# MoE combine reworked: contiguous expert-output stores, a final gather by slot, and gating moved after the gather

A Trainium2 kernel in raw Bass, reviewed for correctness before it was run.

## The reference

~~~python
import numpy as np
import jax
import jax.numpy as jnp
def _softmax(x, axis=-1):
    return jax.nn.softmax(x, axis=axis)
def _gelu(x):
    return jax.nn.gelu(x, approximate=True)
def _silu(x):
    return jax.nn.silu(x)
def _sigmoid(x):
    return jax.nn.sigmoid(x)
def _layernorm(x, axis=-1, eps=1e-05):
    m = jnp.mean(x, axis=axis, keepdims=True)
    v = jnp.var(x, axis=axis, keepdims=True)
    return (x - m) / jnp.sqrt(v + eps)
def _scatter_add(tgt, idx, src, axis=0):
    return tgt.at[idx].add(src)
def _segment_sum(src, seg, n):
    return jax.ops.segment_sum(src, seg, n)
kernel_name = 'mk_audio_tower_d1_tok_audfeat256_r4_9af0e5'
def setup_inputs(seed: int=0):
    np.random.seed(seed)
    _w = jnp.asarray
    def _rec_inputs():
        import jax
        import jax.numpy as jnp
        _rk = jax.random.key(seed)
        x = -5.07413e-05 + 0.999912 * jax.random.normal(jax.random.fold_in(_rk, 1), (128, 125, 64), jnp.float32)
        return x
    x = _rec_inputs()
    def _L0_tok_setup():
        import jax, jax.numpy as jnp
        from jax import lax
        import numpy as np
        B, T, C, K, STRIDE = (16, 4000, 64, 5, 2)
        EPS = 0.001
        key = jax.random.key(seed)
        k0, k1, k2, k3 = jax.random.split(key, 4)
        x = jax.random.normal(k0, (B, T, C), dtype=jnp.float32)
        w = jax.random.normal(k1, (K, 1, C), dtype=jnp.float32) * 0.1
        b = jax.random.normal(k2, (C,), dtype=jnp.float32) * 0.01
        gamma = jnp.ones((C,), dtype=jnp.float32)
        beta = jnp.zeros((C,), dtype=jnp.float32)
        alpha = jnp.full((C,), 0.25, dtype=jnp.float32) + 0.01 * jax.random.normal(k3, (C,), dtype=jnp.float32)
        return {'x': x, 'w': w, 'b': b, 'gamma': gamma, 'beta': beta, 'alpha': alpha}
    _L0_tok_all = _L0_tok_setup()
    _L0_tok_in = {k: v for k, v in _L0_tok_all.items() if k in ('w', 'b', 'gamma', 'beta', 'alpha')}
    del _L0_tok_all
    def _L0_attn_setup():
        import jax, jax.numpy as jnp
        import numpy as np
        def phi_1(z):
            eps = 1e-12
            mask = jnp.abs(z) < eps
            z_safe = jnp.where(mask, eps, z)
            return jnp.where(mask, 1.0, jnp.expm1(z_safe) / z_safe)
        key = jax.random.key(seed)
        ks = jax.random.split(key, 4)
        B, L, Dm, N = (4, 512, 64, 16)
        u = jax.random.normal(ks[0], (B, L, Dm), dtype=jnp.float32)
        A_log = jnp.log(jnp.arange(1, N + 1, dtype=jnp.float32) * 0.1)
        D_param = jnp.ones((Dm,), jnp.float32)
        scale = jnp.ones((Dm,), jnp.float32)
        W_dt = jax.random.normal(ks[1], (Dm, Dm), dtype=jnp.float32) * 0.02
        b_dt = jnp.zeros((Dm,), jnp.float32)
        W_B = jax.random.normal(ks[2], (N, Dm), dtype=jnp.float32) * 0.02
        b_B = jnp.zeros((N,), jnp.float32)
        W_C = jax.random.normal(ks[3], (N, Dm), dtype=jnp.float32) * 0.02
        b_C = jnp.zeros((N,), jnp.float32)
        return dict(u=u, A_log=A_log, D_param=D_param, scale=scale, W_dt=W_dt, b_dt=b_dt, W_B=W_B, b_B=b_B, W_C=W_C, b_C=b_C)
    _L0_attn_all = _L0_attn_setup()
    _L0_attn_in = {k: v for k, v in _L0_attn_all.items() if k in ('A_log', 'D_param', 'scale', 'W_dt', 'b_dt', 'W_B', 'b_B', 'W_C', 'b_C')}
    del _L0_attn_all
    def _L0_ffn_setup():
        import jax, jax.numpy as jnp
        import numpy as np
        D_IN, D_HID, D_OUT = (64, 128, 64)
        N_EXPERTS, TOP_K = (64, 2)
        B, S = (8, 1024)
        key = jax.random.key(seed)
        ks = jax.random.split(key, 8)
        scale_in = 1.0 / np.sqrt(D_IN)
        scale_hid = 1.0 / np.sqrt(D_HID)
        return {'x': jax.random.normal(ks[0], (B, S, D_IN), dtype=jnp.float32), 'Wr': jax.random.uniform(ks[1], (D_IN, N_EXPERTS), jnp.float32, -scale_in, scale_in), 'br': jax.random.uniform(ks[2], (N_EXPERTS,), jnp.float32, -scale_in, scale_in), 'W1': jax.random.uniform(ks[3], (N_EXPERTS, D_IN, D_HID), jnp.float32, -scale_in, scale_in), 'b1': jax.random.uniform(ks[4], (N_EXPERTS, D_HID), jnp.float32, -scale_in, scale_in), 'W2': jax.random.uniform(ks[5], (N_EXPERTS, D_HID, D_OUT), jnp.float32, -scale_hid, scale_hid), 'b2': jax.random.uniform(ks[6], (N_EXPERTS, D_OUT), jnp.float32, -scale_hid, scale_hid)}
    _L0_ffn_all = _L0_ffn_setup()
    _L0_ffn_in = {k: v for k, v in _L0_ffn_all.items() if k in ('Wr', 'br', 'W1', 'b1', 'W2', 'b2')}
    del _L0_ffn_all
    return {'x': x, 'L0_tok_w': _L0_tok_in['w'], 'L0_tok_b': _L0_tok_in['b'], 'L0_tok_gamma': _L0_tok_in['gamma'], 'L0_tok_beta': _L0_tok_in['beta'], 'L0_tok_alpha': _L0_tok_in['alpha'], 'L0_attn_A_log': _L0_attn_in['A_log'], 'L0_attn_D_param': _L0_attn_in['D_param'], 'L0_attn_scale': _L0_attn_in['scale'], 'L0_attn_W_dt': _L0_attn_in['W_dt'], 'L0_attn_b_dt': _L0_attn_in['b_dt'], 'L0_attn_W_B': _L0_attn_in['W_B'], 'L0_attn_b_B': _L0_attn_in['b_B'], 'L0_attn_W_C': _L0_attn_in['W_C'], 'L0_attn_b_C': _L0_attn_in['b_C'], 'L0_ffn_Wr': _L0_ffn_in['Wr'], 'L0_ffn_br': _L0_ffn_in['br'], 'L0_ffn_W1': _L0_ffn_in['W1'], 'L0_ffn_b1': _L0_ffn_in['b1'], 'L0_ffn_W2': _L0_ffn_in['W2'], 'L0_ffn_b2': _L0_ffn_in['b2']}
def reference(x, L0_tok_w, L0_tok_b, L0_tok_gamma, L0_tok_beta, L0_tok_alpha, L0_attn_A_log, L0_attn_D_param, L0_attn_scale, L0_attn_W_dt, L0_attn_b_dt, L0_attn_W_B, L0_attn_b_B, L0_attn_W_C, L0_attn_b_C, L0_ffn_Wr, L0_ffn_br, L0_ffn_W1, L0_ffn_b1, L0_ffn_W2, L0_ffn_b2):
    import jax
    import jax.numpy as jnp
    def _L0_tok_ref(x, w, b, gamma, beta, alpha):
        import jax, jax.numpy as jnp
        from jax import lax
        import numpy as np
        B, T, C, K, STRIDE = (16, 4000, 64, 5, 2)
        EPS = 0.001
        y = lax.conv_general_dilated(x, w, window_strides=(STRIDE,), padding='SAME', dimension_numbers=('NWC', 'WIO', 'NWC'), feature_group_count=C) + b
        mean = jnp.mean(y, axis=(1, 2), keepdims=True)
        var = jnp.var(y, axis=(1, 2), keepdims=True)
        yn = (y - mean) * lax.rsqrt(var + EPS) * gamma + beta
        return jnp.where(yn > 0, yn, alpha * yn)
    def _L0_attn_ref(u, A_log, D_param, scale, W_dt, b_dt, W_B, b_B, W_C, b_C):
        import jax, jax.numpy as jnp
        import numpy as np
        def phi_1(z):
            eps = 1e-12
            mask = jnp.abs(z) < eps
            z_safe = jnp.where(mask, eps, z)
            return jnp.where(mask, 1.0, jnp.expm1(z_safe) / z_safe)
        B, L, Dm = u.shape
        N = A_log.shape[0]
        dt_input = u @ W_dt.T + b_dt
        B_vec = u @ W_B.T + b_B
        C_vec = u @ W_C.T + b_C
        dt = jax.nn.softplus(dt_input)
        A = -jnp.exp(A_log)
        dtA = dt[..., None] * A
        dA = jnp.exp(dtA)
        b = phi_1(dtA) * B_vec[:, :, None, :] * u[..., None]
        a_t = jnp.moveaxis(dA, 1, 0)
        b_t = jnp.moveaxis(b, 1, 0)
        h0 = jnp.zeros((B, Dm, N), u.dtype)
        def step(h, ab):
            a, bb = ab
            h = a * h + bb
            return (h, h)
        _, h_traj = jax.lax.scan(step, h0, (a_t, b_t))
        h_traj = jnp.moveaxis(h_traj, 0, 1)
        h_contrib = jnp.einsum('bln,bldn->bld', C_vec, h_traj)
        y_raw = h_contrib + D_param * u
        return y_raw * scale
    def _L0_ffn_ref(x, Wr, br, W1, b1, W2, b2):
        import jax, jax.numpy as jnp
        import numpy as np
        D_IN, D_HID, D_OUT = (64, 128, 64)
        N_EXPERTS, TOP_K = (64, 2)
        B, S = (8, 1024)
        Bx, Sx, D = x.shape
        xf = x.reshape(-1, D)
        T = xf.shape[0]
        E = Wr.shape[1]
        logits = xf @ Wr + br
        topk_logits, topk_idx = jax.lax.top_k(logits, TOP_K)
        gates = jax.nn.softmax(topk_logits, axis=1)
        combine = jnp.zeros((T, E), xf.dtype).at[jnp.arange(T)[:, None], topk_idx].add(gates)
        out = jnp.zeros((T, W2.shape[-1]), xf.dtype)
        for e in range(E):
            h = jax.nn.relu(xf @ W1[e] + b1[e])
            y = h @ W2[e] + b2[e]
            out = out + combine[:, e:e + 1] * y
        return out.reshape(Bx, Sx, -1)
    h = _L0_tok_ref(x, L0_tok_w, L0_tok_b, L0_tok_gamma, L0_tok_beta, L0_tok_alpha)
    h = h + _L0_attn_ref(_layernorm(h, axis=-1), L0_attn_A_log, L0_attn_D_param, L0_attn_scale, L0_attn_W_dt, L0_attn_b_dt, L0_attn_W_B, L0_attn_b_B, L0_attn_W_C, L0_attn_b_C)
    h = h + _L0_ffn_ref(_layernorm(h, axis=-1), L0_ffn_Wr, L0_ffn_br, L0_ffn_W1, L0_ffn_b1, L0_ffn_W2, L0_ffn_b2)
    return h
_drawn_inputs = setup_inputs
def setup_inputs(seed=0):
    import zlib
    import numpy as np
    out = dict(_drawn_inputs(seed))
    spreads = {'L0_tok_gamma': (1.0, 0.2),
     'L0_tok_beta': (0.0, 0.1),
     'L0_attn_D_param': (1.0, 0.2),
     'L0_attn_scale': (1.0, 0.2),
     'L0_attn_b_dt': (0.0, 0.8),
     'L0_attn_b_B': (0.0, 0.1),
     'L0_attn_b_C': (0.0, 0.1)}
    factors = {'L0_tok_alpha': 2.847, 'L0_attn_W_dt': 7.581, 'L0_ffn_b1': 5.021, 'L0_ffn_b2': 2.835}
    for name, (base, spread) in spreads.items():
        noise = np.random.default_rng([zlib.crc32(name.encode()), seed]).standard_normal(out[name].shape)
        drawn = base * np.exp(spread * noise) if base else spread * noise
        out[name] = jnp.asarray(drawn.astype(out[name].dtype))
    for name, factor in factors.items():
        out[name] = (out[name] * factor).astype(out[name].dtype)
    return out
~~~

## The kernel before

This version passed the check below.

Parts that the change does not touch are left out, as marked.

~~~python
from contextlib import ExitStack
import concourse.bass as bass
from concourse import mybir
F32 = mybir.dt.float32
I32 = mybir.dt.int32
U32 = mybir.dt.uint32
ALU = mybir.AluOpType
ACT = mybir.ActivationFunctionType
ET = mybir.EngineType
AX_X = mybir.AxisListType.X
P = 128
T_IN = 125
C = 64
TAPS = 5
L = 63
GL = 7
NG = L // GL
CHUNKS = 3
GPC = NG // CHUNKS
CL = GL * GPC
N = 16
S = L + 1
DC = 16
NDC = C // DC
U = DC * S
BANK = 512
E = 64
HID = 128
TOK = P * L
PAIRS = 2 * TOK
ROW = 68
TILES = PAIRS // P + E - 1
TPG = 3
GROUPS = TILES // TPG
NOWHERE = 99999.0
EPS_GN = 0.001
EPS_LN = 1e-05
DT_MIN = 1e-19
DT_RESTART = 1e18
NPROJ = C + 2 * N
DVE_HC = (1, 4, 6, 9, 12, 15)
NV = len(DVE_HC)
NPL = N - NV
H_CR, HCV_CR, HCP_CR, ADD_CR, G_CR, H2_CR = 4, 1, 1, 2, 1, 1
RING = 6
WRING = 4
YRING = 4
WROW = HID + 2 * C
def dve_upto(k):
    return sum(j in DVE_HC for j in range(k + 1)) - sum(j + N in DVE_HC for j in range(k + 1, 0))
def pool_upto(k):
    return k + 1 - dve_upto(k)
class Chain:
    def __init__(self, eng, sem, at=0):
        self.eng, self.sem, self.at = eng, sem, at
    def link(self, ins):
        ins.then_inc(self.sem, 1)
        self.at = self.at + 1
        self.eng.wait_ge(self.sem, self.at)
def build(nc, x, w, b, gamma, beta, alpha, A_log, D_param, scale, W_dt, b_dt, W_B, b_B, W_C, b_C,
          Wr, br, W1, b1, W2, b2, out):
    sorted_rows = nc.dram_tensor("sorted_rows", (TILES * P, ROW), F32, kind="Internal").ap()
    expert_out = nc.dram_tensor("expert_out", (PAIRS, C), F32, kind="Internal").ap()
    packed = nc.dram_tensor("packed", (E, P, WROW), F32, kind="Internal").ap()
    with ExitStack() as ctx:
        def sb(name, shape, dt=F32):
            return ctx.enter_context(nc.sbuf_tensor(name, shape, dt))
        def sem(name):
            return ctx.enter_context(nc.semaphore(name))
        XPAIRS = L + 2
        x_w1 = sb("x_w1", [P, XPAIRS * P])
        hg = sb("hg", [P, L, C])
        xp1 = sb("xp1", [P, L, ROW])
        dt_xp2 = sb("dt_xp2", [P, L * ROW])
        xt = sb("xt", [P, XPAIRS * P])
        us_lg = sb("us_lg", [P, C * S])
        bc = sb("bc", [P, 2 * N, S])
        w_ring = sb("w_ring", [P, 4, U])
# ... lines 79 to 91 left out
        eps = sb("eps", [P, 3])
        stats = sb("stats", [P, NG, 6])
        gn = sb("gn", [P, 4])
        ln_s = sb("ln_s", [P, 4, CL])
        pad_rows = sb("pad_rows", [P, TPG, ROW])
        mx = sb("mx", [P, L, 8])
        mi = sb("mi", [P, L, 8], U32)
        top = sb("top", [P, 7, L])
        iota_e = sb("iota_e", [P, E])
        iota_e_i = sb("iota_e_i", [P, E], I32)
        small = sb("small", [P, 10, E])
        small_i = sb("small_i", [P, E], I32)
        slot_i = sb("slot_i", [P, 2, L], I32)
        tile_no_i = sb("tile_no_i", [P, 2], I32)
        tile_no = sb("tile_no", [P, 2])
        tile_e = sb("tile_e", [P, 2])
        te = sb("te", [1, 2 * P], I32)
        out_idx = sb("out_idx", [P, YRING, TPG], I32)
        uT = xt[0:C + 1, 0:3 * GL * P].rearrange("p (k n) -> p k n", k=3)
        dt = dt_xp2[:, 0:C * S]
        xp2 = dt_xp2[:, :].rearrange("p (l r) -> p l r", r=ROW)
        tmp = xt[:, 0:C * S]
        up = xt[:, C * S:2 * C * S]
        us3 = us_lg[:, :].rearrange("p (d s) -> p d s", s=S)
        logits = us_lg[:, 0:L * E].rearrange("p (l e) -> p l e", e=E)
        hh_flat = hh_ring[:, :, :].rearrange("p k n -> p (k n)")
        gtmp = hh_flat[:, 0:CL * C].rearrange("p (l d) -> p l d", d=C)
        mask1 = hh_flat[:, 0:E * L].rearrange("p (e l) -> p e l", l=L)
        mask2 = xt[:, C * S:C * S + E * L].rearrange("p (e l) -> p e l", l=L)
        w_flat = w_ring[:, :, :].rearrange("p k n -> p (k n)")
        cen = w_flat[:, 0:2 * CL * C].rearrange("p (k l d) -> p k l d", k=2, d=C)
        sq = w_flat[:, 2 * CL * C:3 * CL * C].rearrange("p (l d) -> p l d", d=C)
        rank = xt[:, 0:E * L]
        rank3 = rank.rearrange("p (e l) -> p e l", l=L)
        w_in = x_w1[:, 0:WRING * TPG * WROW].rearrange("p (k t n) -> p k t n", k=WRING, n=WROW)
        o = 0
        rows_in = us_lg[:, 0:RING * TPG * ROW].rearrange("p (k t r) -> p k t r", k=RING, r=ROW)
        o += RING * TPG * ROW
        xT_e = us_lg[0:C + 1, o:o + 2 * TPG * P].rearrange("p (k n) -> p k n", k=2)
        o += 2 * TPG * P
        hT_e = us_lg[:, o:o + 2 * TPG * P].rearrange("p (k n) -> p k n", k=2)
        o += 2 * TPG * P
        y_e = us_lg[:, o:o + YRING * TPG * C].rearrange("p (k t d) -> p k t d", k=YRING, d=C)
        y1 = xt[:, 0:L * C].rearrange("p (l d) -> p l d", d=C)
        y2 = xt[:, L * C:2 * L * C].rearrange("p (l d) -> p l d", d=C)
        ps = ctx.enter_context(nc.psum_tensor("ps", [P, 8, BANK], F32))
# ... lines 138 to 194 left out
        s_eexp = sem("s_eexp")
        s_gate = sem("s_gate")
        s_xp2 = sem("s_xp2")
        s_cnt = sem("s_cnt")
        s_tot = sem("s_tot")
        s_te = sem("s_te")
        s_teT = sem("s_teT")
        s_tei = sem("s_tei")
        s_slot = sem("s_slot")
        s_disp = sem("s_disp")
        s_rows = [sem(f"s_rows{k}") for k in range(RING)]
        s_win = [sem(f"s_win{k}") for k in range(WRING)]
        s_rT = sem("s_rT")
        s_rTc = sem("s_rTc")
        s_hid = sem("s_hid")
        s_relu = sem("s_relu")
        s_yps = sem("s_yps")
        s_yb = sem("s_yb")
        s_ye = sem("s_ye")
        s_idx = sem("s_idx")
        s_sc = [sem(f"s_sc{k}") for k in range(YRING)]
        s_yl = [sem(f"s_yl{k}") for k in range(CHUNKS)]
        s_fin = sem("s_fin")
        s_out = sem("s_out")
        def h_buf(k):
            return hh_ring[:, k % 2, :].rearrange("p (d s) -> p d s", s=S)
        def hc_buf(k):
            return hh_ring[:, 2 + k % 2, :].rearrange("p (d s) -> p d s", s=S)
        def settle(eng):
            eng.sem_inc(s_settled, 1)
        def experts(engine, g):
            return nc.values_load_multi_w_load_instructions(te[0:1, bass.ds(4 * g, 4)], engines=[engine],
                                                            min_val=0, max_val=E - 1, skip_runtime_bounds_check_because=
                                                            "te is a count of experts, clamped to E - 1")[1]
        block = ctx.enter_context(nc.Block())
        @block.sync
        def _(sp):
            flat = x.rearrange("b t c -> b (t c)")
            cut = [0] + [min((2 * GL * (g + 1) + 2), T_IN) for g in range(NG - 1)] + [T_IN]
            sp.dma_start(wcol[0:C, 0:1], w[4, 0, :].rearrange("(c a) -> c a", a=1)).then_inc(s_wcol, 16)
            for g in range(NG):
                a, z = cut[g] * C, cut[g + 1] * C
                sp.dma_start(x_w1[:, P + a:P + z], flat[:, a:z]).then_inc(s_x[g], 16)
# ... lines 238 to 242 left out
            sp.dma_start(wst[C + N:NPROJ, C:C + 1], b_C.rearrange("(c a) -> c a", a=1)).then_inc(s_wproj, 16)
            for g in range(NG):
                sp.wait_ge(s_x[g], 16)
                sp.sem_inc(s_xready, 1)
            sp.wait_ge(s_pool, 7)
            sp.dma_start(sorted_rows.rearrange("(p k t) r -> p k (t r)", p=P, t=TPG),
                         pad_rows[:, :, :].rearrange("p t r -> p (t r)").unsqueeze(1).broadcast_to(
                             [P, GROUPS, TPG * ROW])).then_inc(s_padw, 16)
            sp.dma_start(wr[0:C, :], Wr).then_inc(s_moew, 16)
            sp.dma_start(wr[C:C + 1, :], br.rearrange("(a e) -> a e", a=1)).then_inc(s_moew, 16)
            sp.dma_start(packed[:, 0:C, 0:HID], W1).then_inc(s_pack, 16)
            sp.dma_start(packed[:, C:C + 1, 0:HID], b1.unsqueeze(1)).then_inc(s_pack, 16)
            sp.dma_start(packed[:, C + 1:P, 0:HID], W1[:, 0:P - C - 1, :]).then_inc(s_pack, 16)
            sp.dma_start(packed[:, :, HID:HID + C], W2).then_inc(s_pack, 16)
            sp.dma_start(packed[:, :, HID + C:WROW], b2.unsqueeze(1).broadcast_to([E, P, C])).then_inc(s_pack, 16)
            def load_weights(g):
                es = experts(ET.SP, g)
                if g >= WRING:
                    sp.wait_ge(s_yps, g - WRING + 1)
                    sp.wait_ge(s_yb, g - WRING + 1)
                for t in range(TPG):
                    sp.dma_start(w_in[:, g % WRING, t, :], packed[bass.ds(es[t], 1), :, :].rearrange("a p n -> (a p) n")
                                 ).then_inc(s_win[g % WRING], 16)
            def load_rows(g):
                if g >= RING:
                    sp.wait_ge(s_rT, g - RING + 1)
                    sp.wait_ge(s_ye, g - RING + 1)
                sp.dma_start(rows_in[:, g % RING], sorted_rows[g * (TPG * P):(g + 1) * (TPG * P), :].rearrange(
                    "(t p) r -> p t r", t=TPG)).then_inc(s_rows[g % RING], 16)
            sp.wait_ge(s_pack, 16 * 5)
            sp.wait_ge(s_tei, 1)
            sp.wait_ge(s_xT, NG)
            for g in range(WRING):
                load_weights(g)
            sp.wait_ge(s_disp, 16 * 2 * L)
            for g in range(RING):
                load_rows(g)
            for g in range(GROUPS):
                if g + WRING < GROUPS:
                    load_weights(g + WRING)
                if g + RING < GROUPS:
                    load_rows(g + RING)
            for k in range(YRING):
                sp.wait_ge(s_sc[k], 16 * TPG * ((GROUPS + YRING - 1 - k) // YRING))
            eo = expert_out.rearrange("(k b l) d -> k b l d", k=2, l=L)
            for c in range(CHUNKS):
                for k, y in enumerate((y1, y2)):
                    sp.dma_start(y[:, c * CL:(c + 1) * CL, :], eo[k, :, c * CL:(c + 1) * CL, :]
                                 ).then_inc(s_yl[c], 16)
            for c in range(CHUNKS):
                sp.wait_ge(s_fin, c + 1)
                sp.dma_start(out[:, c * CL:(c + 1) * CL, :], hg[:, c * CL:(c + 1) * CL, :]
                             ).then_inc(s_out, 16)
            sp.wait_ge(s_out, 16 * CHUNKS)
        @block.gpsimd
        def _(pool):
            ch = Chain(pool, s_pool)
            ch.link(pool.memset(ident[:, :], 0.0))
            ch.link(pool.memset(ident2[:, :], 0.0))
            pool.affine_select(out=ident[:, :], in_=ident[:, :], compare_op=ALU.not_equal, fill=1.0, base=0,
                               pattern=[[-1, P]], channel_multiplier=1).then_inc(s_ident, 1)
            for s in range(2):
                ch.link(pool.affine_select(out=ident2[:, :], in_=ident2[:, :], compare_op=ALU.not_equal,
                                           fill=1.0, base=-C * s, pattern=[[-1, C]], channel_multiplier=1))
            ch.link(pool.memset(pad_rows[:, :, :], 0.0))
            ch.link(pool.memset(pad_rows[:, :, C:C + 1], 1.0))
            ch.link(pool.memset(pad_rows[:, :, C + 1:C + 2], NOWHERE))
            ch.link(pool.memset(ones[:, :], 1.0))
            ch.link(pool.memset(tri[:, :], 1.0))
# ... lines 312 to 314 left out
            pool.iota(tile_no_i[:, :], [[P, 2]], base=0, channel_multiplier=1).then_inc(s_consts, 1)
            pool.iota(slot_i[:, 0, :], [[1, L]], base=0, channel_multiplier=L).then_inc(s_consts, 1)
            pool.iota(slot_i[:, 1, :], [[1, L]], base=TOK, channel_multiplier=L).then_inc(s_consts, 1)
            pool.memset(us3[:, :, 0:1], 0.0).then_inc(s_consts, 1)
            scale_b = vecs[:, 5, :].unsqueeze(2).broadcast_to([P, C, CL])
            pool.wait_ge(s_vecs, 16 * 6)
            for c in range(CHUNKS):
                pool.wait_ge(s_ln, c + 1)
                pool.tensor_tensor(us3[:, :, 1 + c * CL:1 + (c + 1) * CL],
                                   xp1[:, c * CL:(c + 1) * CL, 0:C].rearrange("p l d -> p d l"),
                                   scale_b, ALU.mult).then_inc(s_us, 1)
            up3 = up.rearrange("p (d s) -> p d s", s=S)
            def make_w(c, k):
# ... lines 328 to 331 left out
                pool.tensor_tensor(w_ring[:, k % 4, :].rearrange("p (d s) -> p d s", s=S),
                                   up3[:, bass.ds(c * DC, DC), :],
                                   bc[:, k:k + 1, :].broadcast_to([P, DC, S]), ALU.mult).then_inc(s_w, 1)
            def chunk(c, last):
                pool.wait_ge(s_add, c * (N + 1) + ADD_CR)
                settle(pool)
                pool.tensor_tensor(hh_ring[:, 4, :].rearrange("p (d s) -> p d s", s=S),
                                   us3[:, bass.ds(c * DC, DC), :],
                                   vecs[:, 4, bass.ds(c * DC, DC)].unsqueeze(2).broadcast_to([P, DC, S]),
                                   ALU.mult).then_inc(s_skip, 1)
                for k in range(N):
                    if k + 2 < N:
# ... lines 344 to 346 left out
                    if k not in DVE_HC:
                        pool.wait_ge(s_h, c * N + k + 1 + H_CR)
                        pool.wait_ge(s_add, c * (N + 1) + k + ADD_CR)
                        pool.tensor_tensor(hc_buf(k), h_buf(k),
                                           bc[:, N + k:N + k + 1, :].broadcast_to([P, DC, S]),
                                           ALU.mult).then_inc(s_hcp, 1)
            pool.wait_ge(s_bdiv, 1)
            pool.wait_ge(s_us, CHUNKS)
            make_w(0, 0)
            make_w(0, 1)
            with pool.Fori(0, NDC - 1) as c:
                chunk(c, False)
            chunk(NDC - 1, True)
            pool.wait_ge(s_padw, 16)
            pool.wait_ge(s_gate, 2)
            pool.wait_ge(s_xp2, 1)
            for k, rows in enumerate((xp1, xp2)):
                for l in range(L):
                    if l % CL == 0:
                        pool.wait_ge(s_slot, CHUNKS * k + l // CL + 1)
                    pool.indirect_dma_start(
                        out=sorted_rows, out_offset=bass.IndirectOffsetOnAxis(ap=slot_i[:, k, l:l + 1], axis=0),
                        in_=rows[:, l, :], in_offset=None).then_inc(s_disp, 16)
            for g in range(GROUPS):
                pool.wait_ge(s_idx, g + 1)
                pool.wait_ge(s_ye, g + 1)
                k = g % YRING
                for t in range(TPG):
                    pool.indirect_dma_start(
                        out=expert_out, out_offset=bass.IndirectOffsetOnAxis(ap=out_idx[:, k, t:t + 1], axis=0),
                        in_=y_e[:, k, t, :], in_offset=None, bounds_check=PAIRS - 1, oob_is_err=False
                    ).then_inc(s_sc[k], 16)
        @block.tensor
        def _(pe):
            def x_transposes(g, k):
                pe.wait_ge(s_xready, g + 1)
                t = banks(2 * k, 2)
                for j in range(GL):
                    last = pe.transpose(t[:, j * P:(j + 1) * P],
                                        x_w1[:, (GL * g + 1 + j) * P:(GL * g + 2 + j) * P], ident[:, :])
                last.then_inc(s_xT, 1)
            def conv(g, k):
                o = ps[:, 6 + [0, 1, 0][k], :]
                for j in range(GL + 2):
                    lo, hi = max(j - 2, 0), min(j, GL - 1)
                    m = lo - (j - 2)
                    last = pe.matmul(o[:, lo * C:(hi + 1) * C], xt[:, (GL * g + j) * P:(GL * g + j + 1) * P],
                                     wconv[:, m:m + hi - lo + 1, :],
                                     start=(j == 0), stop=(j == GL + 1), skip_group_check=True)
                last.then_inc(s_conv, 1)
            pe.wait_ge(s_ident, 1)
# ... lines 398 to 400 left out
            pe.wait_ge(s_wconv, 3)
            for g in range(NG):
                k = g % GPC
                if g < NG - 2:
                    if g > 0:
                        pe.wait_ge(s_xTc, g)
                    x_transposes(g + 2, (k + 2) % 3)
                pe.wait_ge(s_xTc, min(g + 2, NG))
                if g > 0:
                    pe.wait_ge(s_y, g)
# ... lines 411 to 413 left out
            pe.wait_ge(s_wcat, 1)
            pe.wait_ge(s_y, NG)
            def project(first, weights, width, pitch, behind, done, copied):
                for c in range(CHUNKS):
# ... lines 418 to 438 left out
            project(0, wcat[:, :], NPROJ, P, GPC, s_proj, s_projc)
            pe.wait_ge(s_projc, NG)
            with pe.Fori(0, NDC) as c:
                pe.wait_ge(s_h2, c + H2_CR)
# ... lines 443 to 471 left out
            def rows_T(g):
                k = g % 2
                pe.wait_ge(s_rows[g % RING], 16 * (g // RING + 1))
                if g >= 2:
                    pe.wait_ge(s_rTc, g - 1)
# ... lines 477 to 480 left out
            def hidden(g):
                k = g % 2
                pe.wait_ge(s_win[g % WRING], 16 * TPG * (g // WRING + 1))
                pe.wait_ge(s_rTc, g + 1)
                if g >= 2:
# ... lines 486 to 490 left out
            def outputs(g):
                k = g % 2
                pe.wait_ge(s_relu, g + 1)
                if g >= 2:
                    pe.wait_ge(s_yb, g - 1)
                for t in range(TPG):
                    last = pe.matmul(ps[:, 4 + k, t * C:(t + 1) * C], hT_e[:, k, t * P:(t + 1) * P],
# ... lines 498 to 509 left out
        def _(act):
# ... lines 511 to 551 left out
            act.activation(a_exp[:, 0, :], a_log[:, :], ACT.Exp).then_inc(s_acols, 1)
            act.wait_ge(s_projc, NG)
            ch = Chain(act, s_act)
            parts = [[v[:, c * U:(c + 1) * U] for v in (tmp, dt, up)] for c in range(NDC)]
# ... lines 556 to 572 left out
            def exps(c, behind):
                for k in range(N):
# ... lines 575 to 582 left out
                    if k == 2 and behind:
                        sum_out(c - 1)
            exps(0, False)
            with act.Fori(1, NDC) as c:
                exps(c, True)
            sum_out(NDC - 1)
            square(CHUNKS)
            deviation(CHUNKS)
            for n in range(CHUNKS + 1, 2 * CHUNKS):
                square(n)
                if n > CHUNKS + 1:
                    uT_copies(n - 2)
                deviation(n)
            uT_copies(2 * CHUNKS - 2)
            uT_copies(2 * CHUNKS - 1)
            act.wait_ge(s_ediff, CHUNKS)
            act.activation(top[:, 1, :], top[:, 0, :], ACT.Exp).then_inc(s_eexp, 1)
            act.activation(xp2[:, :, 0:C + 1], xp1[:, :, 0:C + 1], ACT.Copy).then_inc(s_xp2, 1)
            for g in range(GROUPS):
                act.wait_ge(s_rT, g + 1)
                if g >= 2:
                    act.wait_ge(s_hid, g - 1)
                act.activation(xT_e[:, g % 2, :], ps[0:C + 1, g % 2, 0:TPG * P], ACT.Copy).then_inc(s_rTc, 1)
        @block.vector
        def _(dve):
            ch = Chain(dve, s_dve)
            dve.memset(x_w1[:, 0:P], 0.0).then_inc(s_zero, 1)
            dve.memset(xt[:, 0:P], 0.0).then_inc(s_zero, 1)
            dve.memset(xt[:, (L + 1) * P:(L + 2) * P], 0.0).then_inc(s_zero, 1)
            dve.memset(x_w1[:, P + T_IN * C:(L + 2) * P], 0.0).then_inc(s_zero, 1)
            for s, n in ((s_h, H_CR), (s_hcv, HCV_CR), (s_hcp, HCP_CR), (s_g, G_CR), (s_h2, H2_CR),
                         (s_add, ADD_CR)):
                dve.sem_inc(s, n)
            dve.memset(wcol[C:P, 0:1], 0.0).then_inc(s_dve, 1)
            dve.memset(eps[:, 0:1], EPS_GN).then_inc(s_dve, 1)
            dve.memset(eps[:, 1:2], EPS_LN).then_inc(s_dve, 1)
            dve.memset(eps[:, 2:3], 1.0).then_inc(s_dve, 1)
            dve.memset(dt.rearrange("p (d s) -> p d s", s=S)[:, :, 0:1], DT_RESTART).then_inc(s_dve, 1)
            dve.memset(bc[:, :, 0:1], 0.0).then_inc(s_dve, 1)
            ch.at = 6
            ch.link(dve.memset(xp1[:, :, C:C + 4], 1.0))
            dve.wait_ge(s_wcol, 16 * 5)
            dve.wait_ge(s_pool, 4)
            for m in range(3):
                dve.tensor_scalar(wconv[:, m, :], ident2[:, :], wcol[:, m:m + 1], None, ALU.mult
                                  ).then_inc(s_wconv, 1)
            dve.wait_ge(s_vecs, 16 * 6)
            with dve.Fori(0, CHUNKS) as c:
                for k in range(GPC):
# ... lines 632 to 634 left out
                    dve.tensor_tensor(y, ps[:, 6 + [0, 1, 0][k], 0:GL * C].rearrange("p (l d) -> p l d", d=C),
                                      vecs[:, 0:1, :].broadcast_to([P, GL, C]), ALU.add).then_inc(s_y, 1)
                    dve.wait_ge(s_y, g + 1)
                    dve.bn_stats(stats[:, bass.ds(g, 1), :].rearrange("p a s -> p (a s)"),
                                 y.rearrange("p l d -> p (l d)")).then_inc(s_dve, 1)
            ch.at = 7 + NG
            dve.wait_ge(s_dve, ch.at)
            dve.bn_aggr(gn[:, 0:2], stats[:, :, :].rearrange("p g s -> p (g s)")).then_inc(s_gnvar, 1)
            dve.wait_ge(s_gnsd, 1)
# ... lines 644 to 664 left out
            def normalise(n, c):
                dve.wait_ge(s_sq, n + 1)
                dve.tensor_reduce(ln_s[:, 1, :], sq, AX_X, ALU.add).then_inc(s_var, 1)
                dve.wait_ge(s_sd, n + 1)
                ch.link(dve.reciprocal(ln_s[:, 0, :], ln_s[:, 2, :]))
# ... lines 670 to 674 left out
            def proj_copies(c):
                for g in range(GPC * c, GPC * (c + 1)):
                    dve.wait_ge(s_proj, g + 1)
                    t = banks((2 * (g % GPC) + 6) % 8, 2)[:, 0:GL * P].rearrange("p (l n) -> p l n", n=P)
                    dve.tensor_copy(dt.rearrange("p (d s) -> p d s", s=S)[:, :, 1 + GL * g:1 + GL * (g + 1)],
                                    t[:, :, 0:C].rearrange("p l n -> p n l")).then_inc(s_dve, 1)
                    dve.tensor_copy(bc[:, :, 1 + GL * g:1 + GL * (g + 1)],
                                    t[:, :, C:NPROJ].rearrange("p l n -> p n l")).then_inc(s_projc, 1)
# ... lines 683 to 691 left out
            proj_copies(CHUNKS - 1)
            dve.wait_ge(s_projc, NG)
            dve.wait_ge(s_acols, 1)
            dve.tensor_scalar(a_exp[:, 1, :], a_exp[:, 0, :], -1.0, None, ALU.mult).then_inc(s_acols, 1)
            dve.tensor_scalar(a_exp[:, 2, :], a_exp[:, 0, :], -0.5, None, ALU.mult).then_inc(s_acols, 1)
            dve.reciprocal(a_exp[:, 3, :], a_exp[:, 0, :]).then_inc(s_acols, 1)
            dve.wait_ge(s_acols, 4)
            dve.tensor_tensor(bc[:, 0:N, :], bc[:, 0:N, :], a_exp[:, 3, :].unsqueeze(2).broadcast_to([P, N, S]),
                              ALU.mult).then_inc(s_bdiv, 1)
            dve.wait_ge(s_us, CHUNKS)
            parts = [[v[:, c * U:(c + 1) * U] for v in (tmp, dt, up, us_lg)] for c in range(NDC)]
            for c, (t, d, r, u) in enumerate(parts):
                dve.wait_ge(s_lnp, c + 1)
                ch.link(dve.scalar_tensor_tensor(out=d, in0=d, scalar=0.0, in1=t, op0=ALU.max, op1=ALU.add))
                dve.tensor_scalar(d, d, DT_MIN, None, ALU.max).then_inc(s_dt, 1)
            dve.wait_ge(s_dt, NDC)
            for c, (t, d, r, u) in enumerate(parts):
                dve.wait_ge(s_r0, c + 1)
                ch.link(dve.tensor_tensor(t, d, r, ALU.mult))
                ch.link(dve.scalar_tensor_tensor(out=t, in0=t, scalar=-2.0, in1=r, op0=ALU.add, op1=ALU.mult))
                dve.tensor_tensor(r, t, u, ALU.mult).then_inc(s_up, 1)
            def times_tanh(i, k):
                wv = w_ring[:, k % 4, :]
                dve.wait_ge(s_w, i + 1)
                dve.wait_ge(s_th, i + 1)
                dve.tensor_tensor(wv, banks(6, 2), wv, ALU.mult).then_inc(s_g, 1)
            def times_c(c, k):
                dve.wait_ge(s_h, c * N + k + 1 + H_CR)
                dve.wait_ge(s_add, c * (N + 1) + k + ADD_CR)
                dve.tensor_tensor(hc_buf(k), h_buf(k), bc[:, N + k:N + k + 1, :].broadcast_to([P, DC, S]),
                                  ALU.mult).then_inc(s_hcv, 1)
            def ssm_chunk(c, last):
                for k in range(N):
# ... lines 725 to 749 left out
            dve.wait_ge(s_consts, 5)
            dve.tensor_copy(iota_e[:, :], iota_e_i[:, :]).then_inc(s_dve, 1)
            ch.at = ch.at + 1
            ch.link(dve.tensor_scalar(small_i[:, 0:2], tile_no_i[:, :], 2, None, ALU.logical_shift_right))
            ch.link(dve.tensor_tensor(tile_no[:, :], tile_no_i[:, :], small_i[:, 0:2], ALU.subtract))
            def choose(c):
# ... lines 756 to 763 left out
                for l in ls:
                    dve.max(mx[:, l, :], logits[:, l, :]).then_inc(s_dve, 1)
                ch.at = ch.at + CL
                dve.wait_ge(s_dve, ch.at)
                for l in ls:
                    dve.max_index(mi[:, l, :], mx[:, l, :], logits[:, l, :]).then_inc(s_dve, 1)
                ch.at = ch.at + CL
                dve.tensor_tensor(top[:, 0, span], mx[:, span, 1], mx[:, span, 0], ALU.subtract
                                  ).then_inc(s_ediff, 1)
                dve.wait_ge(s_dve, ch.at)
                dve.tensor_copy(top[:, 2, span], mi[:, span, 0]).then_inc(s_dve, 1)
                ch.at = ch.at + 1
                ch.link(dve.tensor_copy(top[:, 3, span], mi[:, span, 1]))
                ie = iota_e[:, :].unsqueeze(2).broadcast_to([P, E, CL])
                for j, m in ((2, mask1), (3, mask2)):
                    dve.tensor_tensor(m[:, :, span], ie, top[:, j:j + 1, span].broadcast_to([P, E, CL]),
                                      ALU.is_equal).then_inc(s_dve, 1)
                ch.at = ch.at + 2
            centre(CHUNKS, 0)
# ... lines 783 to 786 left out
            for c in range(CHUNKS):
                choose(c)
            dve.wait_ge(s_dve, ch.at)
            ch.link(dve.tensor_tensor_scan(rank, hh_flat[:, 0:E * L], xt[:, C * S:C * S + E * L], 0.0,
                                           ALU.add, ALU.add))
# ... lines 792 to 796 left out
            tiles, ends, before, base, zero = (small[:, i, :] for i in (3, 4, 5, 6, 9))
            dve.memset(zero, 0.0).then_inc(s_dve, 1)
            ch.at = ch.at + 1
            ch.link(dve.tensor_scalar(small_i[:, :], ps[:, 0, 0:E], float(P - 1), None, ALU.add))
            ch.link(dve.tensor_scalar(small_i[:, :], small_i[:, :], P.bit_length() - 1, None,
                                      ALU.logical_shift_right))
            ch.link(dve.tensor_copy(tiles, small_i[:, :]))
            ch.link(dve.tensor_tensor_scan(ends, tiles, zero, 0.0, ALU.add, ALU.add))
            for j in range(2):
                ch.link(dve.tensor_scalar(small[:, 7 + j, :], ends, tile_no[:, j:j + 1], None, ALU.is_le))
                dve.tensor_reduce(tile_e[:, j:j + 1], small[:, 7 + j, :], AX_X, ALU.add).then_inc(s_te, 1)
            ch.link(dve.tensor_tensor(before, ends, tiles, ALU.subtract))
            ch.link(dve.scalar_tensor_tensor(out=before, in0=before, scalar=float(P), in1=ps[:, 1, 0:E],
                                             op0=ALU.mult, op1=ALU.add))
            dve.tensor_scalar(base[:, 0:1], before[:, 0:1], -1.0, None, ALU.add).then_inc(s_dve, 1)
            ch.at = ch.at + 1
            ch.link(dve.scalar_tensor_tensor(out=base[:, 1:E], in0=before[:, 1:E], scalar=-1.0,
                                             in1=upto[:, 0:E - 1], op0=ALU.add, op1=ALU.subtract))
            dve.tensor_copy(xp1[:, :, C + 1:C + 2], slot_i[:, 0, :].unsqueeze(2)).then_inc(s_dve, 1)
            dve.tensor_copy(xp2[:, :, C + 1:C + 2], slot_i[:, 1, :].unsqueeze(2)).then_inc(s_dve, 1)
            dve.memset(xp2[:, :, C + 3:C + 4], 0.0).then_inc(s_dve, 1)
            ch.at = ch.at + 3
            dve.wait_ge(s_eexp, 1)
            ch.link(dve.tensor_scalar(top[:, 4, :], top[:, 1, :], 1.0, None, ALU.add))
            ch.link(dve.reciprocal(top[:, 5, :], top[:, 4, :]))
            dve.tensor_copy(xp1[:, :, C + 2:C + 3], top[:, 5, :].unsqueeze(2)).then_inc(s_gate, 1)
            dve.tensor_tensor(xp2[:, :, C + 2:C + 3], top[:, 1, :].unsqueeze(2), top[:, 5, :].unsqueeze(2),
                              ALU.mult).then_inc(s_gate, 1)
            for k, m in enumerate((mask1, mask2)):
                for c in range(CHUNKS):
                    span = slice(CL * c, CL * (c + 1))
                    if k == 0:
                        ch.link(dve.tensor_tensor(rank3[:, :, span], rank3[:, :, span],
                                                  base.unsqueeze(2).broadcast_to([P, E, CL]), ALU.add))
                    ch.link(dve.tensor_tensor(m[:, :, span], m[:, :, span], rank3[:, :, span], ALU.mult))
                    ch.link(dve.tensor_reduce(top[:, 6, span], m[:, :, span].rearrange("p e l -> p l e"), AX_X,
                                              ALU.add))
                    dve.tensor_copy(slot_i[:, k, span], top[:, 6, span]).then_inc(s_slot, 1)
                dve.wait_ge(s_slot, CHUNKS * (k + 1))
            dve.wait_ge(s_teT, 1)
            dve.tensor_scalar(te[:, :], ps[0:1, 2, 0:2 * P], float(E - 1), None, ALU.min).then_inc(s_tei, 1)
            def relu(g):
                k = g % 2
                dve.wait_ge(s_hid, g + 1)
                if g >= 2:
                    dve.wait_ge(s_yps, g - 1)
                dve.tensor_scalar(hT_e[:, k, :], ps[:, 2 + k, 0:TPG * P], 0.0, None, ALU.max
                                  ).then_inc(s_relu, 1)
            def gated(g):
                k = g % YRING
                rows = rows_in[:, g % RING]
                dve.wait_ge(s_rows[g % RING], 16 * (g // RING + 1))
                if g >= YRING:
                    dve.wait_ge(s_sc[k], 16 * TPG * (g // YRING))
                dve.tensor_copy(out_idx[:, k, :], rows[:, :, C + 1]).then_inc(s_idx, 1)
                dve.wait_ge(s_win[g % WRING], 16 * TPG * (g // WRING + 1))
                dve.wait_ge(s_yps, g + 1)
                dve.tensor_tensor(y_e[:, k], ps[:, 4 + g % 2, 0:TPG * C].rearrange("p (t d) -> p t d", d=C),
                                  w_in[:, g % WRING, :, HID + C:WROW], ALU.add).then_inc(s_yb, 1)
                dve.wait_ge(s_yb, g + 1)
                dve.tensor_tensor(y_e[:, k], y_e[:, k], rows[:, :, C + 2:C + 3].broadcast_to([P, TPG, C]), ALU.mult
                                  ).then_inc(s_ye, 1)
            relu(0)
            for g in range(GROUPS):
                if g + 1 < GROUPS:
                    relu(g + 1)
                gated(g)
            for c in range(CHUNKS):
                h = hg[:, c * CL:(c + 1) * CL, :]
                dve.wait_ge(s_yl[c], 32)
                ch.link(dve.tensor_tensor(h, h, y1[:, c * CL:(c + 1) * CL, :], ALU.add))
                dve.tensor_tensor(h, h, y2[:, c * CL:(c + 1) * CL, :], ALU.add).then_inc(s_fin, 1)
_INS = ["x", "L0_tok_w", "L0_tok_b", "L0_tok_gamma", "L0_tok_beta", "L0_tok_alpha", "L0_attn_A_log",
        "L0_attn_D_param", "L0_attn_scale", "L0_attn_W_dt", "L0_attn_b_dt", "L0_attn_W_B", "L0_attn_b_B",
        "L0_attn_W_C", "L0_attn_b_C", "L0_ffn_Wr", "L0_ffn_br", "L0_ffn_W1", "L0_ffn_b1", "L0_ffn_W2",
        "L0_ffn_b2"]
def kernel(**inputs):
    import numpy as _np
    import concourse.bacc as _bacc
    from concourse import mybir as _mybir
    from concourse.bass_utils import run_bass_kernel_spmd as _run
    nc = _bacc.Bacc("TRN2", target_bir_lowering=False, num_devices=1)
    arrays, args = {}, []
    for name in _INS:
        a = _np.ascontiguousarray(inputs[name])
        arrays[f"in_{name}"] = a
        args.append(nc.dram_tensor(f"in_{name}", a.shape, _mybir.dt.from_np(a.dtype), kind="ExternalInput").ap())
    args.append(nc.dram_tensor("out_dram", (P, L, C), F32, kind="ExternalOutput").ap())
# ... lines 885 to 888 left out
~~~

## The change

The expert stage no longer scatters gated rows back to token order with bounded indirect DMAs. Each group of three tiles gets its bias on the vector engine and is stored contiguously into `expert_out` from the activation queue. After all stores land, gpsimd gathers each token's two expert rows through `slot_i`. The vector engine then applies the gates (`top[:, 5, :]` and the new `gate2`) and adds both rows to the residual, in nine slices that overlap the output DMAs. This removes the index copy, the per-group gate multiply and the wait of the row ring on the vector engine.

~~~diff
--- before.py
+++ after.py
@@ -59,9 +59,9 @@
         self.eng.wait_ge(self.sem, self.at)
 def build(nc, x, w, b, gamma, beta, alpha, A_log, D_param, scale, W_dt, b_dt, W_B, b_B, W_C, b_C,
           Wr, br, W1, b1, W2, b2, out):
     sorted_rows = nc.dram_tensor("sorted_rows", (TILES * P, ROW), F32, kind="Internal").ap()
-    expert_out = nc.dram_tensor("expert_out", (PAIRS, C), F32, kind="Internal").ap()
+    expert_out = nc.dram_tensor("expert_out", (TILES * P, C), F32, kind="Internal").ap()
     packed = nc.dram_tensor("packed", (E, P, WROW), F32, kind="Internal").ap()
     with ExitStack() as ctx:
         def sb(name, shape, dt=F32):
             return ctx.enter_context(nc.sbuf_tensor(name, shape, dt))
@@ -105,9 +105,9 @@
         tile_no_i = sb("tile_no_i", [P, 2], I32)
         tile_no = sb("tile_no", [P, 2])
         tile_e = sb("tile_e", [P, 2])
         te = sb("te", [1, 2 * P], I32)
-        out_idx = sb("out_idx", [P, YRING, TPG], I32)
+        gate2 = sb("gate2", [P, L])
         uT = xt[0:C + 1, 0:3 * GL * P].rearrange("p (k n) -> p k n", k=3)
         dt = dt_xp2[:, 0:C * S]
         xp2 = dt_xp2[:, :].rearrange("p (l r) -> p l r", r=ROW)
         tmp = xt[:, 0:C * S]
@@ -210,11 +210,10 @@
         s_relu = sem("s_relu")
         s_yps = sem("s_yps")
         s_yb = sem("s_yb")
         s_ye = sem("s_ye")
-        s_idx = sem("s_idx")
-        s_sc = [sem(f"s_sc{k}") for k in range(YRING)]
-        s_yl = [sem(f"s_yl{k}") for k in range(CHUNKS)]
+        s_st = [sem(f"s_st{k}") for k in range(YRING)]
+        s_yl = [sem(f"s_yl{k}") for k in range(NG)]
         s_fin = sem("s_fin")
         s_out = sem("s_out")
         def h_buf(k):
             return hh_ring[:, k % 2, :].rearrange("p (d s) -> p d s", s=S)
@@ -265,9 +264,8 @@
                                  ).then_inc(s_win[g % WRING], 16)
             def load_rows(g):
                 if g >= RING:
                     sp.wait_ge(s_rT, g - RING + 1)
-                    sp.wait_ge(s_ye, g - RING + 1)
                 sp.dma_start(rows_in[:, g % RING], sorted_rows[g * (TPG * P):(g + 1) * (TPG * P), :].rearrange(
                     "(t p) r -> p t r", t=TPG)).then_inc(s_rows[g % RING], 16)
             sp.wait_ge(s_pack, 16 * 5)
             sp.wait_ge(s_tei, 1)
@@ -281,20 +279,13 @@
                 if g + WRING < GROUPS:
                     load_weights(g + WRING)
                 if g + RING < GROUPS:
                     load_rows(g + RING)
-            for k in range(YRING):
-                sp.wait_ge(s_sc[k], 16 * TPG * ((GROUPS + YRING - 1 - k) // YRING))
-            eo = expert_out.rearrange("(k b l) d -> k b l d", k=2, l=L)
-            for c in range(CHUNKS):
-                for k, y in enumerate((y1, y2)):
-                    sp.dma_start(y[:, c * CL:(c + 1) * CL, :], eo[k, :, c * CL:(c + 1) * CL, :]
-                                 ).then_inc(s_yl[c], 16)
-            for c in range(CHUNKS):
-                sp.wait_ge(s_fin, c + 1)
-                sp.dma_start(out[:, c * CL:(c + 1) * CL, :], hg[:, c * CL:(c + 1) * CL, :]
+            for g in range(NG):
+                sp.wait_ge(s_fin, g + 1)
+                sp.dma_start(out[:, g * GL:(g + 1) * GL, :], hg[:, g * GL:(g + 1) * GL, :]
                              ).then_inc(s_out, 16)
-            sp.wait_ge(s_out, 16 * CHUNKS)
+            sp.wait_ge(s_out, 16 * NG)
         @block.gpsimd
         def _(pool):
             ch = Chain(pool, s_pool)
             ch.link(pool.memset(ident[:, :], 0.0))
@@ -366,17 +357,16 @@
                         pool.wait_ge(s_slot, CHUNKS * k + l // CL + 1)
                     pool.indirect_dma_start(
                         out=sorted_rows, out_offset=bass.IndirectOffsetOnAxis(ap=slot_i[:, k, l:l + 1], axis=0),
                         in_=rows[:, l, :], in_offset=None).then_inc(s_disp, 16)
-            for g in range(GROUPS):
-                pool.wait_ge(s_idx, g + 1)
-                pool.wait_ge(s_ye, g + 1)
-                k = g % YRING
-                for t in range(TPG):
+            for k in range(YRING):
+                pool.wait_ge(s_st[k], 16 * ((GROUPS + YRING - 1 - k) // YRING))
+            for l in range(L):
+                for k, y in enumerate((y1, y2)):
                     pool.indirect_dma_start(
-                        out=expert_out, out_offset=bass.IndirectOffsetOnAxis(ap=out_idx[:, k, t:t + 1], axis=0),
-                        in_=y_e[:, k, t, :], in_offset=None, bounds_check=PAIRS - 1, oob_is_err=False
-                    ).then_inc(s_sc[k], 16)
+                        out=y[:, l, :], out_offset=None, in_=expert_out,
+                        in_offset=bass.IndirectOffsetOnAxis(ap=slot_i[:, k, l:l + 1], axis=0)
+                    ).then_inc(s_yl[l // GL], 16)
         @block.tensor
         def _(pe):
             def x_transposes(g, k):
                 pe.wait_ge(s_xready, g + 1)
@@ -597,13 +587,21 @@
             uT_copies(2 * CHUNKS - 1)
             act.wait_ge(s_ediff, CHUNKS)
             act.activation(top[:, 1, :], top[:, 0, :], ACT.Exp).then_inc(s_eexp, 1)
             act.activation(xp2[:, :, 0:C + 1], xp1[:, :, 0:C + 1], ACT.Copy).then_inc(s_xp2, 1)
+            def store(g):
+                act.wait_ge(s_yb, g + 1)
+                act.dma_start(expert_out[g * (TPG * P):(g + 1) * (TPG * P), :].rearrange("(t p) d -> p t d", t=TPG),
+                              y_e[:, g % YRING]).then_inc(s_st[g % YRING], 16)
             for g in range(GROUPS):
                 act.wait_ge(s_rT, g + 1)
                 if g >= 2:
                     act.wait_ge(s_hid, g - 1)
                 act.activation(xT_e[:, g % 2, :], ps[0:C + 1, g % 2, 0:TPG * P], ACT.Copy).then_inc(s_rTc, 1)
+                if g >= 3:
+                    store(g - 3)
+            for g in range(GROUPS - 3, GROUPS):
+                store(g)
         @block.vector
         def _(dve):
             ch = Chain(dve, s_dve)
             dve.memset(x_w1[:, 0:P], 0.0).then_inc(s_zero, 1)
@@ -818,11 +816,9 @@
             ch.at = ch.at + 3
             dve.wait_ge(s_eexp, 1)
             ch.link(dve.tensor_scalar(top[:, 4, :], top[:, 1, :], 1.0, None, ALU.add))
             ch.link(dve.reciprocal(top[:, 5, :], top[:, 4, :]))
-            dve.tensor_copy(xp1[:, :, C + 2:C + 3], top[:, 5, :].unsqueeze(2)).then_inc(s_gate, 1)
-            dve.tensor_tensor(xp2[:, :, C + 2:C + 3], top[:, 1, :].unsqueeze(2), top[:, 5, :].unsqueeze(2),
-                              ALU.mult).then_inc(s_gate, 1)
+            dve.tensor_tensor(gate2[:, :], top[:, 1, :], top[:, 5, :], ALU.mult).then_inc(s_gate, 2)
             for k, m in enumerate((mask1, mask2)):
                 for c in range(CHUNKS):
                     span = slice(CL * c, CL * (c + 1))
                     if k == 0:
@@ -841,32 +837,33 @@
                 if g >= 2:
                     dve.wait_ge(s_yps, g - 1)
                 dve.tensor_scalar(hT_e[:, k, :], ps[:, 2 + k, 0:TPG * P], 0.0, None, ALU.max
                                   ).then_inc(s_relu, 1)
-            def gated(g):
+            def biased(g):
                 k = g % YRING
-                rows = rows_in[:, g % RING]
-                dve.wait_ge(s_rows[g % RING], 16 * (g // RING + 1))
                 if g >= YRING:
-                    dve.wait_ge(s_sc[k], 16 * TPG * (g // YRING))
-                dve.tensor_copy(out_idx[:, k, :], rows[:, :, C + 1]).then_inc(s_idx, 1)
+                    dve.wait_ge(s_st[k], 16 * (g // YRING))
                 dve.wait_ge(s_win[g % WRING], 16 * TPG * (g // WRING + 1))
                 dve.wait_ge(s_yps, g + 1)
                 dve.tensor_tensor(y_e[:, k], ps[:, 4 + g % 2, 0:TPG * C].rearrange("p (t d) -> p t d", d=C),
                                   w_in[:, g % WRING, :, HID + C:WROW], ALU.add).then_inc(s_yb, 1)
-                dve.wait_ge(s_yb, g + 1)
-                dve.tensor_tensor(y_e[:, k], y_e[:, k], rows[:, :, C + 2:C + 3].broadcast_to([P, TPG, C]), ALU.mult
-                                  ).then_inc(s_ye, 1)
             relu(0)
             for g in range(GROUPS):
                 if g + 1 < GROUPS:
                     relu(g + 1)
-                gated(g)
-            for c in range(CHUNKS):
-                h = hg[:, c * CL:(c + 1) * CL, :]
-                dve.wait_ge(s_yl[c], 32)
-                ch.link(dve.tensor_tensor(h, h, y1[:, c * CL:(c + 1) * CL, :], ALU.add))
-                dve.tensor_tensor(h, h, y2[:, c * CL:(c + 1) * CL, :], ALU.add).then_inc(s_fin, 1)
+                biased(g)
+            dve.wait_ge(s_gate, 2)
+            for g in range(NG):
+                span = slice(GL * g, GL * (g + 1))
+                h = hg[:, span, :]
+                dve.wait_ge(s_yl[g], 16 * 2 * GL)
+                for y, gate in ((y1, top[:, 5, span]), (y2, gate2[:, span])):
+                    dve.tensor_tensor(y[:, span, :], y[:, span, :], gate.unsqueeze(2).broadcast_to([P, GL, C]),
+                                      ALU.mult).then_inc(s_dve, 1)
+                ch.at = ch.at + 2
+                dve.wait_ge(s_dve, ch.at)
+                ch.link(dve.tensor_tensor(h, h, y1[:, span, :], ALU.add))
+                dve.tensor_tensor(h, h, y2[:, span, :], ALU.add).then_inc(s_fin, 1)
 _INS = ["x", "L0_tok_w", "L0_tok_b", "L0_tok_gamma", "L0_tok_beta", "L0_tok_alpha", "L0_attn_A_log",
         "L0_attn_D_param", "L0_attn_scale", "L0_attn_W_dt", "L0_attn_b_dt", "L0_attn_W_B", "L0_attn_b_B",
         "L0_attn_W_C", "L0_attn_b_C", "L0_ffn_Wr", "L0_ffn_br", "L0_ffn_W1", "L0_ffn_b1", "L0_ffn_W2",
         "L0_ffn_b2"]
~~~

## The check

The check is the build for the chip, then a run in the instruction-level simulator with its race detector on. The run must end, and the outputs must be finite and agree with the reference within bounds. The ways it can end:

A. it passes
B. a data race: two accesses to the same memory (SBUF, PSUM or DRAM) that nothing orders, a PSUM bank conflict among them
C. a semaphore race: a wait that different increments can meet, or an increment or clear that is not ordered with a wait and can change what the wait sees
D. deadlock or hang: instructions wait on each other for ever, whether the build finds the cycle, the simulator stops, or the run times out
E. NaN or inf turns up in an output or on the way
F. wrong values: finite, but they differ from the reference by more than the check allows
G. a read of memory that was never written or still holds another tile's data, or an access out of bounds
H. the build refuses the kernel: no space, an operand or instruction that the hardware rules do not allow, or a check of the builder such as low-precision accumulation
I. the chip stops the program with an error

## The review, before the run

**Dispatch rows (`xp1`, `xp2`): least trusted.** The dispatch still sends the full 68-column row: `in_=rows[:, l, :]` for both `xp1` and `xp2`. The change deletes both gate writes into column C+2.
- `xp1` stays covered, because `dve.memset(xp1[:, :, C:C + 4], 1.0)` fills columns 64 to 67.
- `xp2` has no such memset. Its shown writers are ACT's copy of `0:C + 1`, DVE's copy into `C + 1`, and `dve.memset(xp2[:, :, C + 3:C + 4], 0.0)`. Nothing now writes column 66.

`xp2` views `dt_xp2`, which is 63·68 = 4284 words wide. The earlier tenant `dt` covers only `0:C * S`, which is 4096 words. Column 66 of row l is word 68·l + 66.
- For l = 59 that is 4078, so stale but finite `dt` is read.
- For l = 60, 61 and 62 it is 4146, 4214 and 4282, all past `dt`.

Those three words per partition are never written, and three dispatch DMAs read them. The value is not used later: DVE no longer reads `rows_in`, and ACT copies only `ps[0:C + 1, ...]`. The read itself still happens, and `load_rows` would carry the NaN on from `sorted_rows`. The surviving C+3 memset and the filler written into `packed[:, C + 1:P, 0:HID]` suggest that unused bytes in a DMA must be initialised here.

**Store ring.** `store(g)` waits `s_yb >= g + 1`. `biased(g)` waits `s_st[k] >= 16 * (g // YRING)`, exactly the earlier stores of that slot, so only one is in flight per semaphore. The final pool waits are for 16, 16, 16 and 15 stores, 63 in total. The ACT loop issues 0 to 59 and the tail issues 60 to 62. Safe.

**ACT blocking on stores.** `store(g-3)` comes after the copy for g. `biased(g-3)` needs `relu(g-2)` and `outputs(g-3)`, which need ACT copies only through about g-1. No cycle is visible. PE's main loop is partly hidden, but two transpose banks limit its lookahead.

**`rows_in`.** Dropping the `s_ye` wait is sound. The DVE reader is gone, and `s_rT` covers the PE transposes. `s_ye` has no shown use left.

**`w_in` and PSUM banks 4 and 5.** They are still released by `s_yb`, which fires when the bias add completes. Safe.

**`expert_out`.** 63 stores of 384 rows fill 24192 = `TILES * P` rows. Slots index this same space. The gathers start only after all `s_st` waits, so DRAM read-after-write is ordered.

**`y1`, `y2` over `rank` and `mask2` in `xt`.** The last DVE reads are chained before `s_slot`, and the pool also waits on the stores that follow them. Safe.

**Gather counts.** Each `s_yl[g]` receives 7·2·16 = 224, and DVE waits for `16 * 2 * GL` = 224. Waiting for the full sum is safe although 14 DMAs share the semaphore.

**Final combine.** Two `s_dve` increments match `ch.at + 2`, and the two adds into `h` are ordered by `ch.link`. `s_fin` reaches 9 and `s_out` reaches 144, as awaited.

**`then_inc(s_gate, 2)`.** One instruction replaces two increments, so both waits for 2 are met. An increment of 2 on a compute instruction is unusual and is a small build risk.

**Space and numerics.** `gate2` costs 252 bytes per partition against 48 for `out_idx`; a rough sum stays below the roughly 208 KiB that the Trainium skill's SBUF page calls usable. Multiplying by the gate after the bias gives the same formula.

The unwritten word is the only suspicion that no line closes. It may be reported as an uninitialised read or as NaN on the way. It passes only if DMA sources go unchecked.

A 0.17, B 0.04, C 0.02, D 0.03, E 0.24, F 0.02, G 0.42, H 0.05, I 0.01

Forecast: G.

## The result

The version read memory that it had not written, or went out of bounds.

~~~text
RuntimeError: Attempt to read data for sbuf tensor dt_xp2 (id: 9) accessed memory that's partially uninitialized
~~~

## The repair

A later version passed the same check. Against the failing version:

~~~diff
--- before.py
+++ after.py
@@ -806,19 +806,19 @@
             ch.link(dve.tensor_tensor(before, ends, tiles, ALU.subtract))
             ch.link(dve.scalar_tensor_tensor(out=before, in0=before, scalar=float(P), in1=ps[:, 1, 0:E],
                                              op0=ALU.mult, op1=ALU.add))
             dve.tensor_scalar(base[:, 0:1], before[:, 0:1], -1.0, None, ALU.add).then_inc(s_dve, 1)
             ch.at = ch.at + 1
             ch.link(dve.scalar_tensor_tensor(out=base[:, 1:E], in0=before[:, 1:E], scalar=-1.0,
                                              in1=upto[:, 0:E - 1], op0=ALU.add, op1=ALU.subtract))
             dve.tensor_copy(xp1[:, :, C + 1:C + 2], slot_i[:, 0, :].unsqueeze(2)).then_inc(s_dve, 1)
             dve.tensor_copy(xp2[:, :, C + 1:C + 2], slot_i[:, 1, :].unsqueeze(2)).then_inc(s_dve, 1)
-            dve.memset(xp2[:, :, C + 3:C + 4], 0.0).then_inc(s_dve, 1)
+            dve.memset(xp2[:, :, C + 2:C + 4], 1.0).then_inc(s_dve, 1)
             ch.at = ch.at + 3
             dve.wait_ge(s_eexp, 1)
             ch.link(dve.tensor_scalar(top[:, 4, :], top[:, 1, :], 1.0, None, ALU.add))
             ch.link(dve.reciprocal(top[:, 5, :], top[:, 4, :]))
             dve.tensor_tensor(gate2[:, :], top[:, 1, :], top[:, 5, :], ALU.mult).then_inc(s_gate, 2)
             for k, m in enumerate((mask1, mask2)):
                 for c in range(CHUNKS):
                     span = slice(CL * c, CL * (c + 1))
                     if k == 0:
~~~

## Why

**The fault.** The change deletes two writes into column C+2 of the dispatch rows:

- `dve.tensor_copy(xp1[:, :, C + 2:C + 3], top[:, 5, :].unsqueeze(2))`
- `dve.tensor_tensor(xp2[:, :, C + 2:C + 3], ...)`

The gates no longer travel with the rows, so no later step needs that column. The dispatch, however, still sends the whole 68-column record with `in_=rows[:, l, :]`.

For `xp1` the deletion is harmless, because `ch.link(dve.memset(xp1[:, :, C:C + 4], 1.0))` writes columns 64 to 67. `xp2` has no such line. Its remaining shown writers are:

- ACT's copy into `0:C + 1`, which covers columns 0 to 64
- DVE's copy into `C + 1`, which is column 65
- `dve.memset(xp2[:, :, C + 3:C + 4], 0.0)`, which is column 67

Column 66 has no writer.

**Why only part of the column counts as uninitialised.** `xp2` is a view of `dt_xp2`, which has 63·68 = 4284 words per partition. The earlier tenant `dt` is `dt_xp2[:, 0:C * S]`. Its restart memset and the projection copies fill words 0 to 4095.

Column 66 of row l is word 68·l + 66. Up to l = 59 (word 4078) it holds an old `dt` value, written through another view of the same tensor, so it should not count as uninitialised. For l = 60, 61 and 62 the words are 4146, 4214 and 4282, past the end of `dt`, and nothing ever wrote them.

**Order of events.** gpsimd passes `pool.wait_ge(s_gate, 2)` and `pool.wait_ge(s_xp2, 1)`, then sends the `xp1` rows (k = 0). It then walks the `xp2` rows (k = 1). At l = 60 of that walk the DMA source is words 4080 to 4147, of which word 4146 is unwritten and the rest are written. That fits "partially uninitialized" on `dt_xp2`. The message does not name the instruction. This DMA is the first read in the shown code that fits.

**The repair.** One line changes: `dve.memset(xp2[:, :, C + 2:C + 4], 1.0)` replaces the memset of C+3 alone. All 68 columns of every `xp2` row now have a writer.

The memset is also ordered before the dispatch. Its `s_dve` increment is counted in `ch.at + 3`. The next `ch.link` waits for one more than that count, its own increment included, and the instruction that raises `s_gate` comes after it.

It is a cure of the read: the bytes become defined before the DMA takes them. It does not correct a result, since no shown consumer uses column 66 after the change. ACT copies only `ps[0:C + 1, ...]`, and DVE no longer reads `rows_in`. The fill value therefore carries no meaning; the same line also turns column 67 of `xp2` from 0.0 to 1.0, and the repaired version passed.

The store ring, the gather by `slot_i`, `gate2`, the increment of 2 on `s_gate` and the nine-slice combine are untouched by the repair. They passed with it, so none of them needed a change.

**Not settled.** The PE lines that transpose `rows_in` are left out, so whether they take columns 66 and 67 is not shown. A narrower dispatch record that drops the dead columns would be another way out (not run).

## On a chip

Probably only the checker objects: a chip would copy whatever bits stand in those three words into column 66 of `sorted_rows`, and no shown code uses that column, since ACT takes only `ps[0:C + 1, ...]`. This rests on the shown code, with the PE transpose lines left out; nothing was run on a chip.

## The review in hindsight

The review named the cause and chose the right letter. The deciding step was to compare the deleted writes with a reader that had not shrunk, `in_=rows[:, l, :]`. It then separated `xp1`, which the memset of `C:C + 4` covers, from `xp2`, which has no such line.

The arithmetic made it firm. With 4096 words of `dt` under a 4284-word tensor, rows up to 59 read old but written data, and rows 60 to 62 read words 4146, 4214 and 4282, which nothing wrote. Stopping at "`dt` was here before" would have closed the suspicion wrongly.

It also judged that the value is unused, and the repair bears that out with an arbitrary 1.0. The 0.24 on E covered how the same read might be reported; the message settles that the source read itself is refused. The places it called safe were left unchanged by the repair and passed.

## What to carry to other kernels

When a change stops writing one field of a packed record, list every reader that still moves the whole record, DMAs included, even if no later step uses that field. Take the union of the remaining writers, column by column, and do it for each record buffer separately, since one may have a blanket memset and its twin may not. Where the buffer is a view over an older tenant, compare the two lengths in words: beyond the older tenant, a column that no other line writes was never written, and inside it such a column holds stale data.
